# A change to a kernel

A Trainium2 kernel in Tile. Each change is traced through the code before it is run; then its result is given, and at the end why.

## The inputs

From the reference program:

~~~python
kernel_name = 'mk_decoder_preln_d1_seqx_r2_07b9dd'
~~~

The reference program's inputs, by name, type and shape:

~~~text
x: float32 [2, 2048, 512]
ctx_1024: float32 [2, 154, 512]
L0_attn_w_qkv: float32 [512, 1536]
L0_attn_proj_matrix: float32 [16, 32, 128]
L0_attn_w_out: float32 [512, 512]
L0_attn_b_out: float32 [512]
L0_xattn_Wq: float32 [512, 512]
L0_xattn_bq: float32 [512]
L0_xattn_Wk: float32 [512, 512]
L0_xattn_bk: float32 [512]
L0_xattn_Wv: float32 [512, 512]
L0_xattn_bv: float32 [512]
L0_xattn_Wo: float32 [512, 512]
L0_xattn_bo: float32 [512]
L0_ffn_router_w: float32 [512, 8]
L0_ffn_w_gate: float32 [8, 512, 256]
L0_ffn_w_up: float32 [8, 512, 256]
L0_ffn_w_down: float32 [8, 256, 512]
L0_ffn_ws_gate: float32 [512, 512]
L0_ffn_ws_up: float32 [512, 512]
L0_ffn_ws_down: float32 [512, 512]
~~~

## The kernel

This version passes the check below. Parts that the changes do not touch are left out, as marked.

~~~python
import math
from contextlib import ExitStack
import concourse.bass as bass
import concourse.tile as tile
from concourse import mybir
from concourse.masks import make_identity
from concourse._compat import with_exitstack
F32 = mybir.dt.float32
FR = mybir.dt.float32r
AF = mybir.ActivationFunctionType
ALU = mybir.AluOpType
AX = mybir.AxisListType
PSUM = bass.MemoryType.PSUM
DRAM = bass.MemoryType.DRAM
P = 128
D = 512
NC = D // P
H = 16
HD = 32
FEAT = 128
TB = 512
NT = TB // P
E = 8
TOPK = 6
F = 256
NF = F // P
LN_EPS = 1e-5
Z_EPS = 1e-8
LAG = 3
SC = 4
GROUP = 2
# ... lines 32 to 58 left out
):
    nc = tc.nc
    tokens = x.shape[0]
    nblk = tokens // TB
    bpb = nblk // batches
    keys = ctx_t.shape[1] // batches
    const = ctx.enter_context(tc.tile_pool(name="const", bufs=1))
    big = ctx.enter_context(tc.tile_pool(name="big", bufs=17))
    work = ctx.enter_context(tc.tile_pool(name="work", bufs=4))
    small = ctx.enter_context(tc.tile_pool(name="small", bufs=4))
    ps = ctx.enter_context(tc.tile_pool(name="ps", bufs=8 - SC, space=PSUM))
    sc = ctx.enter_context(tc.tile_pool(name="sc", bufs=SC, space=PSUM))
    dram = ctx.enter_context(tc.tile_pool(name="dram", bufs=1, space=DRAM))
    summed_up = ctx.enter_context(ExitStack())
    rows = ctx.enter_context(ExitStack())
    rowp = rows.enter_context(tc.tile_pool(name="rowp", bufs=1, side="right"))
    kvp = summed_up.enter_context(tc.tile_pool(name="kvp", bufs=4, side="right"))
    attending = ctx.enter_context(ExitStack())
    early = attending.enter_context(tc.tile_pool(name="early", bufs=5))
    ident = const.tile([P, P], F32, name="ident")
    make_identity(nc, ident)
    power = const.tile([P, 1], F32, name="power")
    nc.gpsimd.memset(power, -0.5)
    ones = const.tile([P, HD], F32, name="ones")
    nc.gpsimd.memset(ones, 1.0)
    def chunked(w):
        return w.rearrange("(c p) n -> p c n", p=P)
    def bank(name):
        return ps.tile([P, 512], F32, tag="ps", name=name)
    def eight(shape, dtype, name):
        return big.tile(shape, dtype, tag="b8", name=name)
    def half(name, dtype=F32):
        return work.tile([P, 512], dtype, tag="kp", name=name, bufs=9)
    def pair_of(name, n=TB):
        return work.tile([P, 2, n], FR, tag="hl", name=name, bufs=4)
    def tile_of(d, b, t):
        at = b * TB + t * P
        return d[at : at + P, :]
    def load_row(d, name):
        row = rowp.tile([P, D], F32, tag="row", name=name)
        nc.sync.dma_start(out=row, in_=d.to_broadcast([P, D]))
        return row
    def low(dst, src, hi, eng=None):
        (eng or nc.vector).tensor_tensor(dst, src, hi.bitcast(F32), ALU.subtract)
    def load_weight(w, name):
        raw = eight([P, NC, w.shape[1]], F32, f"raw_{name}")
        for k in range(NC):
            nc.sync.dma_start(out=raw[:, k], in_=w[k * P : (k + 1) * P, :])
        return [raw[:, k] for k in range(NC)]
# ... lines 108 to 121 left out
    TERMS = ((0, 0), (1, 0), (0, 1))
    def product(dst, pairs):
        todo = [(a[i], b[j]) for a, b in pairs for i, j in TERMS]
        for n, (a, b) in enumerate(todo):
            nc.tensor.matmul(dst, lhsT=a, rhs=b, start=n == 0, stop=n == len(todo) - 1)
            yield
    def project(dst, w, col, src):
        return product(
            dst,
            [
                (
                    (w[0][:, k, col : col + P], w[1][:, k, col : col + P]),
                    (src[0][:, k, :], src[1][:, k, :]),
                )
                for k in range(NC)
            ],
        )
    def times(dst, src, t, w):
        rows = slice(t * P, (t + 1) * P)
        return product(
            dst,
            [
                ((src[0][:, k, rows], src[1][:, k, rows]), (w[0][:, k, :], w[1][:, k, :]))
                for k in range(w[0].shape[1])
            ],
        )
    class Dense:
        def __init__(self):
            self.waiting = []
            self.timed = []
        def add(self, *parts):
            self.waiting += parts
        def after(self, n, do):
            self.timed.append([n, do])
        def tick(self):
            for timer in self.timed:
                timer[0] -= 1
            due = [t for t in self.timed if t[0] <= 0]
            self.timed = [t for t in self.timed if t[0] > 0]
            for _, do in due:
                do()
        def fill(self, n=None):
            while (self.waiting or self.timed) and (n is None or n > 0):
                if self.waiting:
                    try:
                        next(self.waiting[0])
                    except StopIteration:
                        self.waiting.pop(0)
                        continue
                self.tick()
                n = n and n - 1
        def run(self):
            while self.waiting:
                self.fill(1)
        def until(self, made, key):
            while key not in made:
                self.fill(1)
    dense = Dense()
    class Columns:
        first = True
        def batch(self):
            self.first = True
        def matmul(self, *args, **kw):
            ins = nc.tensor.matmul(*args, **kw)
            tc.keep_in_program_order(ins)
    columns = Columns()
    def fl(k, f):
        return int((k + 1) * f + 1e-6) - int(k * f + 1e-6)
    def normalize(xs, name, xn=None, pinned=False):
        xn = xs if xn is None else xn
        st = small.tile([P, 6], F32, tag="st", name=f"st_{name}")
        mv = small.tile([P, 2], F32, tag="mv", name=f"mv_{name}")
        sd = small.tile([P, 1], F32, tag="sd", name=f"sd_{name}")
        rs = small.tile([P, 1], F32, tag="rs", name=f"rs_{name}")
# ... lines 196 to 204 left out
    def transposed(xn, xt, t, name):
        pt = ps.tile([P, NC, P], F32, tag="ps", name=f"pt_{name}")
        for c in range(NC):
            nc.tensor.transpose(pt[:, c, :], xn[:, c * P : (c + 1) * P], ident)
        rows = slice(t * P, (t + 1) * P)
        nc.scalar.copy(xt[0][:, :, rows], pt)
        low(xt[1][:, :, rows], pt, xt[0][:, :, rows])
    def layernorm(d, b, at, xts, name, loaded=None):
        made = {}
        def values(t):
            if t == 0:
                xts[b] = new_xt(f"{name}{b}")
            tile = load_tile(d, at, t, f"{name}{b}_") if loaded is None else loaded[:, t]
            made[t] = normalize(tile, f"{name}{b}_{t}")
            yield from ()
        def turn(t):
            transposed(made.pop(t), xts[b], t, f"{name}{b}_{t}")
            yield
            yield
        return [values(t) for t in range(NT)], [turn(t) for t in range(NT)]
    def new_xt(name):
        return [eight([P, NC, TB], FR, f"{n}_{name}") for n in ("xh", "xl")]
    def load_block(d, name):
        whole = eight([P, NT, D], F32, name)
        nc.gpsimd.dma_start(out=whole, in_=d.rearrange("(t p) d -> p t d", p=P))
        return whole
    def load_tile(d, b, t, name):
        xs = work.tile([P, D], F32, tag="xs", name=f"xs{name}{b}_{t}", bufs=5)
        nc.sync.dma_start(out=xs, in_=tile_of(d, b, t))
        return xs
    def stack(dst, d, parts=(0, 1, 0)):
        for r, part in enumerate(parts):
            nc.sync.dma_start(
                out=dst[r * HD : (r + 1) * HD].bitcast(F32),
                in_=d[part].rearrange("(h d) n -> d h n", d=HD),
            )
    def store_pair(d, hl):
        nc.sync.dma_start(out=d.rearrange("r p n -> p r n"), in_=hl.bitcast(F32))
    open_early = [True]
    def out_tile(name, src, dst, row, parts, w):
        if open_early:
            xs = early.tile([P, D], F32, tag="eq", name=f"xr_{name}")
        else:
            xs = work.tile([P, D], F32, tag="xs", name=f"xr_{name}", bufs=5)
        nc.sync.dma_start(out=xs, in_=src)
        nc.gpsimd.tensor_tensor(xs, xs, row, ALU.add)
        po = bank(f"po_{name}")
        yield from product(po, [(part, (w[0][:, c, :], w[1][:, c, :])) for c, part in enumerate(parts)])
        nc.vector.tensor_tensor(xs, xs, po, ALU.add)
        dense.after(8, lambda: nc.sync.dma_start(out=dst, in_=xs))
    x1 = [dram.tile([TB, D], F32, name=f"x1_{b}") for b in range(nblk)]
    x2 = [dram.tile([TB, D], F32, name=f"x2_{b}") for b in range(nblk)]
# ... lines 257 to 266 left out
    for t in range(NT):
        pt = ps.tile([P, NC, P], F32, tag="ps", name=f"pt_a0_{t}")
# ... lines 269 to 285 left out
    qd = [[dram.tile([2, P, TB], F32, name=f"qd{b}_{c}") for c in range(NC)] for b in range(nblk)]
    stks, vas, kps = {}, {}, {}
    def to_heads(hl, d, src):
        nc.scalar.copy(hl[:, 0], src)
        low(hl[:, 1], src, hl[:, 0])
        store_pair(d, hl)
    def features(src, name, e=None):
        e = half(f"e_{name}") if e is None else e
        nc.scalar.activation(e, src, AF.Relu, scale=-1.0)
        nc.scalar.activation(e, e, AF.Exp, scale=-1.0)
        nc.vector.scalar_tensor_tensor(e, src, 0.0, e, ALU.max, ALU.add)
        return e
    def key_chunk(b, c):
        pk = bank(f"pk{b}_{c}")
        yield from project(pk, wk, c * P, xts[b])
        kd = dram.tile([2, P, TB], F32, tag=f"kd{c}", name=f"kd{b}_{c}", bufs=2)
        to_heads(pair_of(f"khl{b}_{c}"), kd, pk)
        def read():
            stks[b, c] = eight([3 * HD, 4, TB], FR, f"kst{b}_{c}")
            stack(stks[b, c], kd)
        dense.after(8, read)
    def value_tile(b, t):
        if t == 0:
            vas[b] = eight([P, NT, D], F32, f"va{b}")
        pv = bank(f"pv{b}_{t}")
        yield from times(pv, xts[b], t, wv)
        nc.scalar.copy(vas[b][:, t], pv)
    def query_chunk(b, c):
        pq = bank(f"pq{b}_{c}")
        yield from project(pq, wq, c * P, xts[b])
        to_heads(pair_of(f"qhl{b}_{c}"), qd[b][c], pq)
    def key_features(b, c, t):
        if (b % bpb, c, t) == (0, 0, 0):
            bt = b // bpb
            kaccs.append(eight([P, H * FEAT], F32, f"kacc{bt}"))
            nc.gpsimd.memset(kaccs[bt], 0.0)
        rows = slice(t * P, (t + 1) * P)
        pp = sc.tile([P, 4, FEAT], F32, tag="sc", name=f"pp{b}_{c}_{t}")
        for h in range(4):
            head = slice((4 * c + h) * FEAT, (4 * c + h + 1) * FEAT)
            nc.tensor.matmul(
                pp[:, h], lhsT=stks[b, c][:, h, rows], rhs=pst[:, head], start=True, stop=True
            )
        kp = features(pp.rearrange("p h f -> p (h f)"), f"k{b}_{c}_{t}")
        acc = kaccs[b // bpb][:, c * 512 : (c + 1) * 512]
        nc.gpsimd.tensor_tensor(acc, acc, kp, ALU.add)
        kps[b, c, t] = kp
    def key_values(b, c, t):
        bt = b // bpb
        if len(pkvs) == bt:
            pkvs.append(ps.tile([P, NC, FEAT], F32, tag="ps", name=f"pkv{bt}"))
            made_kv.append(0)
        kp = kps.pop((b, c, t))
        for h in range(4):
            col = (4 * c + h) * HD
            columns.matmul(
                pkvs[bt][h * HD : (h + 1) * HD, c, :],
                lhsT=vas[b][:, t, col : col + HD],
                rhs=kp[:, h * FEAT : (h + 1) * FEAT],
                start=made_kv[bt] == 0,
                stop=b % bpb == bpb - 1 and t == NT - 1,
                skip_group_check=True,
            )
        made_kv[bt] += 1
        if made_kv[bt] == bpb * NC * NT:
            summary(bt)
    def summary(bt):
        kvt = work.tile([P, NC, FEAT], F32, tag="kp", name=f"kvt{bt}", bufs=9)
        nc.vector.tensor_copy(kvt, pkvs[bt])
        pt = ps.tile([P, NC, P], F32, tag="ps", name=f"ptkv{bt}")
        for c in range(NC):
            nc.tensor.transpose(pt[:, c, :], kvt[:, c, :], ident)
        kvs.append(kvp.tile([P, H, HD], F32, tag="kv", name=f"kv{bt}"))
        nc.vector.tensor_copy(
            kvs[bt].rearrange("p h d -> p (h d)"), pt.rearrange("p c n -> p (c n)")
        )
        ksz = kvp.tile([P, NC, 4, HD], F32, tag="kv", name=f"ksz{bt}")
        nc.gpsimd.memset(ksz, 0.0)
        kszs.append(ksz)
        pks = bank(f"pks{bt}")
        for c in range(NC):
            nc.tensor.matmul(
                pks[c * HD : (c + 1) * HD, :],
                lhsT=ones,
                rhs=kaccs[bt][:, c * 512 : (c + 1) * 512],
                start=True,
                stop=True,
            )
        ks = half(f"ks{bt}")
        nc.vector.tensor_copy(ks, pks)
        dense.fill(0)
        pt = ps.tile([P, 4, P], F32, tag="ps", name=f"ptks{bt}")
        for h in range(4):
            nc.tensor.transpose(pt[:, h, :], ks[:, h * FEAT : (h + 1) * FEAT], ident)
        for c in range(NC):
            nc.vector.tensor_copy(ksz[:, c, :, c : c + 1], pt[:, :, c * HD : c * HD + 1])
    for b in range(nblk):
        ln, tr = layernorm(x, b + 1, b + 1, xts, "a") if b + 1 < nblk else ([], [])
        dense.add(key_chunk(b, 0), value_tile(b, 0), value_tile(b, 1), key_chunk(b, 1))
        dense.add(value_tile(b, 2), *ln[:1], value_tile(b, 3), *ln[1:2], key_chunk(b, 2), *ln[2:3])
        dense.add(*tr[:1], query_chunk(b, 0), *ln[3:], *tr[1:2], key_chunk(b, 3))
        dense.add(*tr[2:3], query_chunk(b, 1), *tr[3:], query_chunk(b, 2), query_chunk(b, 3))
    qsts, qps, pds, nums, numd, zrs, zds, ats = {}, {}, {}, {}, {}, {}, {}, {}
    def load_queries(b, c):
        qsts[b, c] = eight([3 * HD, 4, TB], FR, f"qst{b}_{c}")
        stack(qsts[b, c], qd[b][c])
    def query_features(b, c, h):
        head = slice((4 * c + h) * FEAT, (4 * c + h + 1) * FEAT)
        pp = sc.tile([P, TB], F32, tag="sc", name=f"pqp{b}_{c}_{h}")
        nc.tensor.matmul(pp, lhsT=pst[:, head], rhs=qsts[b, c][:, h, :], start=True, stop=True)
        e = None
        if b < bpb and h:
            e = early.tile([P, TB], F32, tag="eq", name=f"eq{b}_{c}_{h}")
        qps[b, c, h] = features(pp, f"q{b}_{c}_{h}", e)
    def numerators(b, c):
        if c == 0:
            if b < bpb:
                numd[b] = dram.tile([P, NC, TB], F32, name=f"numd{b}")
            else:
                nums[b] = eight([P, NC, TB], F32, f"num{b}")
        pn = bank(f"pn{b}_{c}")
        for h in (3, 2, 1, 0):
            columns.matmul(
                pn[h * HD : (h + 1) * HD, :],
                lhsT=kvs[b // bpb][:, 4 * c + h, :],
                rhs=qps[b, c, h],
                start=True,
                stop=True,
            )
        if b < bpb:
            num = half(f"num{b}_{c}")
            nc.vector.tensor_copy(num, pn)
            dense.after(8, lambda: nc.sync.dma_start(out=numd[b][:, c], in_=num))
        else:
            nc.vector.tensor_copy(nums[b][:, c], pn)
    def denominators(b, c):
        if c == 0:
            pds[b] = bank(f"pd{b}")
        for h in range(4):
            columns.matmul(
                pds[b][h * HD : (h + 1) * HD, :],
                lhsT=kszs[b // bpb][:, c, h, :],
                rhs=qps.pop((b, c, h)),
                start=c == 0,
                stop=c == NC - 1,
                skip_group_check=True,
            )
        if c == NC - 1:
            reciprocals(b, pds.pop(b))
    def reciprocals(b, pd):
        den = half(f"den{b}")
        nc.vector.tensor_scalar(den, pd, Z_EPS, None, ALU.add)
        dd = dram.tile([4, NC, TB], F32, name=f"dd{b}")
        for h in range(4):
            nc.sync.dma_start(out=dd[h], in_=den[h * HD : h * HD + NC, :])
        z = small.tile([P, H * TB // P], F32, tag="z", name=f"z{b}", bufs=1)
        flat = "h c n -> (h c n)"
        zd = dram.tile([4, NC, TB], F32, name=f"zd{b}")
        def turned():
            nc.sync.dma_start(out=z, in_=dd.rearrange(flat).rearrange("(p n) -> p n", p=P))
        def stored():
            tc.keep_in_program_order(nc.vector.reciprocal(z, z))
            nc.sync.dma_start(out=zd.rearrange(flat).rearrange("(p n) -> p n", p=P), in_=z)
        dense.after(10, turned)
        dense.after(60 if b < bpb - 1 else 26 if b < nblk - 1 else 24, stored)
        zds[b] = zd
    def load_numerators(b):
        nums[b] = eight([P, NC, TB], F32, f"num{b}")
        nc.gpsimd.dma_start(out=nums[b], in_=numd[b])
    def load_reciprocals(b, c):
        two = pair_of(f"zr{b}_{c}").bitcast(F32)
        for h in range(4):
            nc.sync.dma_start(
                out=two[h * HD : (h + 1) * HD],
                in_=zds[b][h : h + 1, c : c + 2].to_broadcast([HD, 2, TB]),
            )
        for i in range(2):
            zrs[b, c + i] = two[:, i]
    def attended(b, c):
        if c == 0:
            ats[b] = [eight([P, NC, TB], FR, f"at{b}_{i}") for i in range(2)]
        at = nums[b][:, c]
        nc.gpsimd.tensor_tensor(at, at, zrs.pop((b, c)), ALU.mult)
        nc.scalar.copy(ats[b][0][:, c], at)
        low(ats[b][1][:, c], at, ats[b][0][:, c])
    def attention_out(b, t):
        if not 0 <= b < nblk:
            return
        rows = slice(t * P, (t + 1) * P)
        hi, lo = ats[b]
        parts = [(hi[:, c, rows], lo[:, c, rows]) for c in range(NC)]
        yield from out_tile(f"a{b}_{t}", tile_of(x, b, t), tile_of(x1[b], 0, t), bout, parts, wout)
    def attention_outs(b):
        return [attention_out(b, t) for t in range(NT)]
    scale = 1.0 / math.sqrt(HD)
    heads_rows = 4 * keys
    nj = -(-heads_rows // P)
    pairs = []
    for h in range(4):
        for j in range(nj):
            first, last = max(h * keys, j * P), min((h + 1) * keys, (j + 1) * P)
            if first < last:
                pairs.append((h, j, first - j * P, last - j * P, first - h * keys))
    order = sorted(range(len(pairs)), key=lambda i: ([p[0] for p in pairs[:i]].count(pairs[i][0]), i))
    nkeys = batches * keys
    bq_sb = const.tile([P, NC], F32, name="bq_sb")
    bk_sb = const.tile([P, NC], F32, name="bk_sb")
    nc.sync.dma_start(out=bq_sb, in_=bq)
    nc.sync.dma_start(out=bk_sb, in_=bk)
    ckd = [dram.tile([2, P, nkeys], F32, name=f"ckd{c}") for c in range(NC)]
    vd = [dram.tile([keys, D], F32, name=f"vd{bt}") for bt in range(batches)]
    ct = []
    def context_load():
        craw = eight([P, NC, nkeys], F32, "craw")
        nc.sync.dma_start(out=craw, in_=chunked(ctx_t))
        for i in range(2):
            ct.append(eight([P, NC, nkeys], FR, f"ct{i}"))
        nc.scalar.copy(ct[0], craw)
        low(ct[1], craw, ct[0], nc.gpsimd)
    def context_key(c, w):
        pk = bank(f"xpk{c}")[:, :nkeys]
        yield from project(pk, w, c * P, ct)
        kf = half(f"kf{c}")[:, :nkeys]
        nc.vector.tensor_scalar(kf, pk, bk_sb[:, c : c + 1], scale, ALU.add, ALU.mult)
        hl = pair_of(f"xkhl{c}", nkeys)
        nc.scalar.copy(hl[:, 0], kf)
        low(hl[:, 1], kf, hl[:, 0])
        store_pair(ckd[c], hl)
    def context_value(bt, first, w, row):
        n = min(P, keys - first)
        at = bt * keys + first
        pv = bank(f"xpv{bt}_{first}")
        yield from product(
            pv[:n, :],
            [
                (
                    (ct[0][:, k, at : at + n], ct[1][:, k, at : at + n]),
                    (w[0][:, k, :], w[1][:, k, :]),
                )
                for k in range(NC)
            ],
        )
        v = half(f"v{bt}_{first}")
        nc.vector.tensor_tensor(v[:n], pv[:n, :], row[:n], ALU.add)
        nc.sync.dma_start(out=vd[bt][first : first + n], in_=v[:n])
    ksts, vbds = {}, {}
    def load_keys(bt, c):
        ksts[bt, c] = res.tile([3 * HD, 4, keys], FR, tag="keys", name=f"xkst{bt}_{c}", bufs=4)
        for r, part in enumerate((0, 0, 1)):
            nc.gpsimd.dma_start(
                out=ksts[bt, c][r * HD : (r + 1) * HD].bitcast(F32),
                in_=ckd[c][part].rearrange("(h d) n -> d h n", d=HD)[
                    :, :, bt * keys : (bt + 1) * keys
                ],
            )
    def load_values(bt):
        vbd = vbp.tile([P, NC, len(pairs), HD], F32, tag="vbd", name=f"vbd{bt}")
        nc.gpsimd.memset(vbd, 0.0)
        for i, (h, _, r0, r1, key) in enumerate(pairs):
            nc.sync.dma_start(
                out=vbd[r0:r1, :, i, :],
                in_=vd[bt][key : key + r1 - r0].rearrange("k (c h d) -> k c h d", c=NC, h=4)[
                    :, :, h, :
                ],
            )
        vbds[bt] = vbd
    qts, xsts, es, atts, cxs, xs1 = {}, {}, {}, {}, {}, {}
    def cross_query(b, c):
        if b >= nblk:
            return
        pq = bank(f"xpq{b}_{c}")
        yield from project(pq, xwq, c * P, qts[b])
        hl = pair_of(f"xhl{b}_{c}")
        bias = bq_sb[:, c : c + 1]
        nc.scalar.activation(hl[:, 0], pq, AF.Identity, bias=bias)
        nc.vector.scalar_tensor_tensor(
            hl[:, 1], pq, bias, hl[:, 0].bitcast(F32), ALU.add, ALU.subtract
        )
        d = dram.tile([2, P, TB], F32, tag=f"xqd{c}", name=f"xqd{b}_{c}", bufs=2)
        store_pair(d, hl)
        def read():
            xsts[b, c] = eight([3 * HD, 4, TB], FR, f"xst{b}_{c}")
            stack(xsts[b, c], d)
        dense.after(30 if b > 1 else 18, read)
    def scores(b, c, t):
        name = f"{b}_{c}_{t}"
        bt = b // bpb
        nb = small.tile([P, 4], F32, tag="nb", name=f"nb{name}")
        sm = small.tile([P, 4], F32, tag="sm", name=f"sm{name}")
        e = work.tile([P, 4, keys], F32, tag="kp", name=f"xe{name}", bufs=9)
        for g in range(2):
            two = slice(2 * g, 2 * g + 2)
            psc = sc.tile([P, 2, keys], F32, tag="sc", name=f"psc{name}_{g}")
            for i in range(2):
                h = 2 * g + i
                nc.tensor.matmul(
                    psc[:, i],
                    lhsT=xsts[b, c][:, h, t * P : (t + 1) * P],
                    rhs=ksts[bt, c][:, h, :],
                    start=True,
                    stop=True,
                )
            nc.vector.tensor_reduce(nb[:, two], psc, AX.X, ALU.max, negate=True)
            for i in range(2):
                h = 2 * g + i
                nc.scalar.activation(
                    e[:, h, :], psc[:, i], AF.Exp, bias=nb[:, h : h + 1],
                    accum_out=sm[:, h : h + 1],
                )
        nc.vector.reciprocal(sm, sm)
        nc.gpsimd.tensor_tensor(e, e, sm.unsqueeze(2).to_broadcast([P, 4, keys]), ALU.mult)
        es[b, c, t] = e.rearrange("p h k -> p (h k)")
    def turn(b, c, t):
        whole = nj - 1
        left = heads_rows - whole * P
        if t == 0:
            atts[b, c] = (
                eight([P, whole, TB], F32, f"att{b}_{c}"),
                half(f"rest{b}_{c}"),
                ps.tile([P, NT, P], F32, tag="ps", name=f"tail{b}_{c}"),
            )
        e = es.pop((b, c, t))
        att, rest, tail = atts[b, c]
        pt = ps.tile([P, whole, P], F32, tag="ps", name=f"xpt{b}_{c}_{t}")
        for j in range(whole):
# ... lines 611 to 618 left out
    def values(b, c):
        if c == 0:
            cxs[b] = [eight([P, NC, TB], FR, f"cx{b}_{i}") for i in range(2)]
        att, rest, _ = atts.pop((b, c))
        pc = bank(f"pc{b}_{c}")
        seen = [0] * 4
        for i in order:
# ... lines 626 to 628 left out
            nc.tensor.matmul(
                pc[h * HD : (h + 1) * HD, :],
                lhsT=vbds[b // bpb][:n, c, i, :],
                rhs=att[:, j, :] if j < nj - 1 else rest[:n],
                start=seen[h] == 0,
# ... lines 634 to 639 left out
    def cross_out(b, t):
        if b < 0:
            return
        hi, lo = cxs[b]
        rows = slice(t * P, (t + 1) * P)
        parts = [(hi[:, c, rows], lo[:, c, rows]) for c in range(NC)]
        yield from out_tile(f"x{b}_{t}", tile_of(x1[b], 0, t), tile_of(x2[b], 0, t), bor, parts, xwo)
# ... lines 647 to 650 left out
    rw = const.tile([P, NC, HD], F32, name="rw")
    nc.gpsimd.memset(rw, 0.0)
    nc.sync.dma_start(out=rw[:, :, :E], in_=chunked(router_w))
    before = const.tile([P, E, E], F32, name="before")
# ... lines 655 to 665 left out
    xn2 = {b: dram.tile([TB, D], F32, name=f"xn2_{b}") for b in range(GROUP, nblk)}
    def expert_ahead(b):
        made = {}
        def values(t):
            if b < GROUP:
                made[t] = normalize(load_tile(x2[b], 0, t, f"f{b}_"), f"f{b}_{t}")
            else:
                made[t] = load_tile(xn2[b], 0, t, f"f{b}_")
            yield from ()
        def turn(t):
            if t == 0:
                raws[b] = eight([P, NC, TB], F32, f"xt{b}")
            pt = sc.tile([P, NC, P], F32, tag="sc", name=f"ptf{b}_{t}")
            xn = made.pop(t)
            for c in range(NC):
                nc.tensor.transpose(pt[:, c, :], xn[:, c * P : (c + 1) * P], ident)
            nc.scalar.copy(raws[b][:, :, t * P : (t + 1) * P], pt)
            yield
            yield
            if t == NT - 1 and b > 1 and b % GROUP == GROUP - 1:
                dense.after(16, lambda: route(b - b % GROUP))
        return [values(t) for t in range(NT)], [turn(t) for t in range(NT)]
    def normalize_ahead(b, t):
        xs = normalize(load_tile(x2[b], 0, t, f"n{b}_"), f"n{b}_{t}")
        dense.after(8, lambda: nc.sync.dma_start(out=tile_of(xn2[b], 0, t), in_=xs))
        yield from ()
    def route(b):
        ls = []
        for j in range(GROUP):
            pl = sc.tile([P, TB], F32, tag="sc", name=f"pl{b + j}")
# ... lines 696 to 705 left out
            nc.scalar.copy(ls[j], pl)
        dense.after(14, lambda: turn_scores(b, ls))
    def turn_scores(b, ls):
        lg = little("lg", b)
        for j in range(GROUP):
            pr = sc.tile([P, NT, NC, HD], F32, tag="sc", name=f"pr{b + j}")
# ... lines 712 to 721 left out
        m = small.tile([P, GROUP * NT], F32, tag="m", name=f"m{b}", bufs=1)
# ... lines 723 to 725 left out
        nc.scalar.activation(s, s, AF.Exp)
        dense.after(14, lambda: rank(b, s, m))
    wide = [P, GROUP * NT, E]
    def little(tag, b):
        return small.tile(wide, F32, tag=tag, name=f"{tag}{b}", bufs=1)
    def rank(b, s, m):
        two = small.tile(wide, F32, tag="gates", bufs=2, name=f"gates{b}")
# ... lines 733 to 746 left out
        def chosen():
            nc.vector.tensor_reduce(rk, gt, AX.X, ALU.add)
            nc.vector.scalar_tensor_tensor(two, rk, float(TOPK), s, ALU.is_lt, ALU.mult)
            for j in range(GROUP):
                gates[b + j] = two[:, j * NT : (j + 1) * NT]
                if b >= GROUP:
                    dense.after(14 + 14 * j, lambda at=b + j: store_gates(at))
        dense.after(14, chosen)
    gated = {g: dram.tile([E, GROUP, TB], F32, name=f"gated{g}") for g in range(GROUP, nblk, GROUP)}
    def store_gates(b):
        pgt = sc.tile([P, NT, P], F32, tag="sc", name=f"pgt{b}")
        for t in range(NT):
            nc.tensor.transpose(pgt[:E, t, :], gates[b][:, t, :], ident)
        gt = half(f"gt{b}")
        nc.scalar.copy(gt[:E], pgt[:E].rearrange("e t n -> e (t n)"))
        g = b - b % GROUP
        nc.sync.dma_start(out=gated[g][:, b - g, :], in_=gt[:E])
# ... lines 764 to 766 left out
    NP = 7
    KH = NC // 2
    quarter = [P, 2, KH, P]
    DH = D // 2
    LAST = len(todo3) - 1
    wdl = dram.tile([P, 2, NF, D], F32, name="wdl")
    ORDER = (0, 1, 5, 6, 2, 3, 4)
    wds = [dram.tile([P, NP, 2, DH], F32, name=f"wds{u}") for u in range(len(units))]
    wqs = [
        [dram.tile([P, 2, 2, 2, KH, P], F32, name=f"wqs{u}_{j}") for j in range(4)]
# ... lines 777 to 780 left out
    def load_unit(n):
# ... lines 782 to 787 left out
        if n:
            rawd = late.tile([P, NF, D], F32, tag="rd", name=f"rd{n}", bufs=1)
# ... lines 790 to 793 left out
    def summed(a, b, op, name, shape, eager):
        s = half(name)
        s = s.rearrange("p (g k n) -> p g k n", g=2, k=KH) if len(shape) == 4 else s
        if eager:
            nc.vector.tensor_tensor(s, a, b, op)
        else:
            held(nc.gpsimd.tensor_tensor(s, a, b, op))
        return s
    def prepare(n, j):
# ... lines 803 to 813 left out
        else:
# ... lines 815 to 829 left out
            else:
                ops = [summed(a[0][1], sums.pop(n)[1], ALU.subtract, f"s4_{n}", quarter, not n)]
            for o, src in enumerate(ops):
                nc.scalar.copy(pair[:, o, 0], src)
                low(pair[:, o, 1], src, pair[:, o, 0], nc.gpsimd if n and o else nc.vector)
            many = len(ops)
            dense.after(
                8,
                lambda: nc.sync.dma_start(out=wqs[u][j][:, :many], in_=pair[:, :many].bitcast(F32)),
            )
        if j == 2 and n < len(units):
# ... lines 841 to 844 left out
            def store():
                for s, (h, f) in ((0, (0, 0)), (1, (0, 1)), (4, (1, 1))):
                    nc.sync.dma_start(
                        out=wds[u][:, ORDER.index(s)],
                        in_=wd[:, :, f, h * DH : (h + 1) * DH].bitcast(F32),
                    )
            dense.after(12, store)
            if u == todo3[LAST][1]:
                dense.after(12, lambda: nc.sync.dma_start(out=wdl, in_=wd.bitcast(F32)))
        yield from ()
    def down_sums(n):
        rawd = wraw.pop(n)[1]
        a = [[rawd[:, f, h * DH : (h + 1) * DH] for f in range(NF)] for h in range(2)]
        one, two = (half(f"ds{n}_{i}").rearrange("p (s n) -> p s n", s=2) for i in range(2))
        def total(dst, x, y, op):
            nc.gpsimd.tensor_tensor(dst, x, y, op)
# ... lines 861 to 868 left out
        def store():
            for i in range(2):
                at = 2 + 2 * i
                nc.sync.dma_start(out=wds[n][:, at : at + 2], in_=pair[:, i].bitcast(F32))
        dense.after(10, store)
        yield from ()
    t2s = {}
# ... lines 876 to 892 left out
    def tokens_part(g, s):
        lo, hi = slice(0, KH), slice(KH, NC)
        xop = xops[g, s] = eight([P, 2, KH, TB], FR, f"xo{g}_{s}")
        if s == 2:
            src = t2s.pop(g)
        else:
            src = raws[g + (s in (3, 6))][:, hi if s in (1, 4, 6) else lo]
        nc.scalar.copy(xop[:, 0], src)
        low(xop[:, 1], src, xop[:, 0])
        yield from ()
    def tokens_parts(g, parts):
        return [
            token_difference(g, "abcd".index(x)) if x in "abcd" else tokens_part(g, int(x))
            for x in parts
        ]
    def products(n):
        g = todo3[n][0][0]
        banks, s1, u2, u3 = [None] * 2, [None] * 2, [None] * 2, [None] * 2
        def part(s):
            w, xop = wops.pop((n, s)), xops[g, s]
            first = s in (0, 2, 5)
            for i in range(2):
# ... lines 915 to 947 left out
    def activated(n, i, f, dst, gate, up):
        nc.scalar.activation(dst, gate, AF.Silu)
        nc.vector.tensor_tensor(dst, dst, up, ALU.mult)
        if len(units) <= n < LAST:
            hidden(n, i, f, dst)
            return
        pair = pair_of(f"hp{n}_{i}_{f}")
        nc.scalar.copy(pair[:, 0], dst)
        low(pair[:, 1], dst, pair[:, 0], nc.gpsimd if i else nc.vector)
        hts[n, i, f] = pair[:, 0], pair[:, 1]
    hraw, hops, grows, dops, sumaccs = {}, {}, {}, {}, {}
    def load_gates(n):
        if len(units) <= n < len(todo3) and units[todo3[n][1]][3] is not None:
            group, e = todo3[n]
            grows[n] = []
            for j in range(GROUP):
                row = work.tile([P, TB], F32, tag="xs", name=f"gr{n}_{j}", bufs=5)
                nc.sync.dma_start(
                    out=row, in_=gated[group[0]][e : e + 1, j, :].to_broadcast([P, TB])
                )
                grows[n].append(row)
    def split(dst, src, eng):
        nc.scalar.copy(dst[0], src)
        low(dst[1], src, dst[0], eng)
    def hidden(n, i, f, h):
# ... lines 973 to 975 left out
        if (f, i) != (0, 1):
# ... lines 977 to 980 left out
            return
        b11, b12, b21, b22 = (hraw.pop((n, f, i)) for f, i in ((0, 0), (0, 1), (1, 0), (1, 1)))
        eng = [nc.vector if k in [] else nc.gpsimd for k in range(4)]
        eng[0].tensor_tensor(b11, b12, b11, ALU.subtract)
# ... lines 985 to 993 left out
    def load_down(n, half):
        if n == LAST:
            wdown[n] = eight([P, 2, NF, D], FR, f"wd{n}")
            nc.sync.dma_start(out=wdown[n].bitcast(F32), in_=wdl)
            return
        d = eight([P, 4 - half, 2, DH], FR, f"wdo{n}_{half}")
        nc.sync.dma_start(
            out=d.bitcast(F32), in_=wds[todo3[n][1]][:, 4 * half : min(NP, 4 * half + 4)]
        )
        for k in range(4 - half):
            dops[n, ORDER[4 * half + k]] = d[:, k]
    def down_products(n):
# ... lines 1006 to 1008 left out
        def part(s):
            if s == 0 and u == 0:
                for j in range(2):
                    sumaccs[g, j] = late.tile([P, 2, 2, TB], F32, tag="acc", name=f"sum{g}_{j}", bufs=2)
                sumaccs[g] = late.tile([P, 2, TB], F32, tag="rd", name=f"sum{g}", bufs=1)
            w, t = dops.pop((n, s)), hops.pop((n, s))
            new = s in (0, 5, 2)
            for i in range(2):
                if new:
                    banks[i] = sc.tile([P, TB], F32, tag="sc", name=f"pf{n}_{s}_{i}")
# ... lines 1019 to 1045 left out
    def finished(g, j):
        b = g + j
        xb = []
        def part(t):
# ... lines 1050 to 1052 left out
            pt = sc.tile([P, NC, P], F32, tag="sc", name=f"pto{b}_{t}")
# ... lines 1054 to 1066 left out
    def load_accs(group):
        for b in group:
            accs[b] = late.tile([P, NT, D], F32, tag="acc", name=f"acc{b}", bufs=2)
            for t in range(NT):
                nc.sync.dma_start(out=accs[b][:, t, :], in_=tile_of(x2[b], 0, t))
        yield from ()
    def down(n, i):
        group, u = todo3[n]
        b = group[i]
        e = units[u][3]
        wd = wdown[n]
        pairs = [hts.pop((n, i, f)) for f in range(NF)]
        for t in range(NT):
            rows = slice(t * P, (t + 1) * P)
            pf = sc.tile([P, D], F32, tag="sc", name=f"pf{u}_{b}_{t}")
            yield from product(
                pf,
                [
                    ((s[0][:, rows], s[1][:, rows]), (wd[:, 0, f, :], wd[:, 1, f, :]))
                    for f, s in enumerate(pairs)
                ],
            )
            acc = accs[b][:, t, :]
            if e is None:
                nc.vector.tensor_tensor(acc, acc, pf, ALU.add)
            else:
                nc.vector.scalar_tensor_tensor(
                    acc, pf, gates[b][:, t, e : e + 1], acc, ALU.mult, ALU.add
                )
            if u == len(units) - 1:
                nc.sync.dma_start(out=tile_of(out, b, t), in_=acc)
    todo = []
    chunks = [(b, c) for b in range(nblk) for c in range(NC)]
    shift = 2
    per = NC * NT
    def query_step(m):
        at, h = divmod(m, 4)
        if at < bpb * NC:
            if h == 0 and at + 1 < bpb * NC:
                load_queries(*chunks[at + 1])
            query_features(*chunks[at], h)
    def sums_step(m):
        columns.batch()
        ready = len(todo) if m >= (nblk - bpb) * per - shift else len(todo) - LAG + 1
        for i in reversed(range(ready)):
            key_values(*todo.pop(i))
        at, h = divmod(m, 4)
        if m >= 0 and at and h == 3:
            numerators(*chunks[at - 1])
            denominators(*chunks[at - 1])
    for n in range(nblk * per):
        b, c, t = n // per, n // NT % NC, n % NT
        dense.fill(58 if n == 0 else fl(n, 9.25) if n < 32 else fl(n, 9.5))
        if (b, c, t) == (nblk - 1, 0, 0):
            context_load()
        if (b, c, t) == (nblk - 1, 1, 0):
            xwk = split_weight(wk_t, "xwk")
            dense.add(*(context_key(i, xwk) for i in range(NC)))
        if (b, c, t) == (nblk - 1, 2, 0):
            xwv = split_weight(wv_t, "xwv")
            bvr = half("bvr")
            nc.sync.dma_start(out=bvr, in_=bv.to_broadcast([P, D]))
            for bt in range(batches):
                dense.add(*(context_value(bt, at, xwv, bvr) for at in range(0, keys, P)))
        if (b, c, t) == (nblk - 1, 3, 0):
            load_numerators(0)
            load_reciprocals(0, 0)
            bout = load_row(b_out, "bout")
        dense.until(stks, (b, c))
        key_features(b, c, t)
        todo.append((b, c, t))
        m = n - bpb * per - shift
        if m == -4:
            load_queries(0, 0)
        if m >= 0:
            query_step(m)
        if n % 2 and len(todo) > LAG:
            sums_step(m)
    for m in range((nblk - bpb) * per - shift, (nblk - bpb) * per + NT):
        dense.fill(5)
        query_step(m)
        if m % 2:
            sums_step(m)
        if m % 4 == 1:
            load_queries(*chunks[bpb * NC])
    wout = split_weight(w_out, "wout")
    steps = chunks[bpb * NC :]
    ahead = {n: ((n - 1) // 2, (n - 1) % 2 * 2) for n in range(1, 13)}
    for n in range(len(steps) + 1):
        if n < len(steps):
            b, c = steps[n]
            if n + 1 < len(steps):
                load_queries(*steps[n + 1])
        if n + 1 in ahead:
            load_reciprocals(*ahead[n + 1])
        if n >= len(steps) - 1:
            load_reciprocals(nblk - 2, 2 * (n - len(steps) + 1))
        if n == len(steps) - 1:
            ln, tr = layernorm(x1[1], 1, 0, qts, "x")
            dense.add(*ln[:3])
            ln = ln[3:]
        if n == 7:
            ln, tr = layernorm(x1[0], 0, 0, qts, "x")
            dense.add(*ln[:3])
            ln = ln[3:]
        if n == 8:
            dense.add(*tr[:1], *ln, *tr[1:])
        if n == 11:
            dense.add(*(cross_query(0, i) for i in range(NC)))
        for i in range(2):
            if n < len(steps):
                query_features(b, c, 2 * i)
                query_features(b, c, 2 * i + 1)
            dense.fill(fl(2 * n + i, 13 if n < 12 else 14))
            if n in ahead:
                attended(ahead[n][0], ahead[n][1] + i)
                if ahead[n][1] and i:
                    whole = ahead[n][0]
                    if whole < nblk - 2:
                        dense.add(*attention_outs(whole))
                    if whole + 1 < bpb:
                        load_numerators(whole + 1)
            if n and i:
                columns.batch()
                numerators(*steps[n - 1])
                denominators(*steps[n - 1])
        if n == 10:
            xwq = split_weight(wq_t, "xwq")
        if n == 11:
            open_early.clear()
            attending.close()
            res = attending.enter_context(tc.tile_pool(name="res", bufs=1))
            for i in range(NC):
                load_keys(0, i)
    summed_up.close()
    vbp = attending.enter_context(tc.tile_pool(name="vbp", bufs=1, side="right"))
    steps = [(b, c, t) for b in range(nblk) for c in range(NC) for t in range(NT)]
    for n in range(len(steps) + LAG + 1):
        if n < len(steps):
            b, c, t = steps[n]
            k = NT * c + t
            dense.until(xsts, (b, c))
            scores(b, c, t)
            if b == 0:
                if k == 0:
                    load_values(0)
                if k < 2:
                    attended(nblk - 2, 2 * k)
                    attended(nblk - 2, 2 * k + 1)
                if k in (NC - 1 + 0, NC + 1 + 0):
                    load_reciprocals(nblk - 1, k - 0 - NC + 1)
                if NC + 0 <= k < 2 * NC + 0:
                    attended(nblk - 1, k - NC - 0)
                if k == 8:
                    bor = load_row(bo, "bor")
                    xwo = split_weight(wo_t, "xwo")
            if b == 0 and k == 0:
                outs = [[attention_out(nblk - i, t) for t in range(NT)] for i in (2, 1)]
                new = [cross_query(1, i) for i in range(NC)]
                kinds = {"L": ln, "a": outs[0], "T": tr, "b": outs[1], "q": new}
                dense.add(*(kinds[x].pop(0) for x in "TLTTTqaqaaaqbqbbb"))
            if k == LAG + 0 and b:
                outs = [cross_out(b - 1, i) for i in range(NT)]
                new = [cross_query(b + 1, i) for i in range(NC)]
                if b + 1 < nblk:
                    ln, tr = layernorm(x1[b + 1], b + 1, 0, qts, "x", xs1.pop(b + 1))
                    kinds = {"L": ln, "o": outs, "T": tr, "q": new}
                    dense.add(*(kinds[x].pop(0) for x in "LLLoTLTTToqoqoqq"))
                else:
                    dense.add(outs[0], tr[0], ln[3], outs[1], *tr[1:])
            if b == nblk - 1 and k == 1:
                ln, tr = expert_ahead(0)
                dense.add(*ln[:3])
                load_unit(0)
            if b == nblk - 1 and k == 9:
                ln, tr = expert_ahead(1)
                ready = products(0)
                dense.add(prepare(0, 0), *ln[:3], tokens_part(0, 0), tokens_part(0, 1))
                dense.add(tr[0], ready[0], ln[3], *tr[1:], ready[1], *outs[2:])
            dense.fill(fl(k, 9.5 if b == 0 else 7.75 if b < nblk - 1 else 5.5))
            if k == 8 and b + 2 < nblk:
                xs1[b + 2] = load_block(x1[b + 2], f"x1_{b + 2}")
            if b % bpb == bpb - 1 and b + 1 < nblk and c > 0 and t == 1:
                load_keys(b // bpb + 1, c - 1)
            if b % bpb == 0 and b and k == 0:
                load_keys(b // bpb, NC - 1)
        if LAG <= n < len(steps) + LAG:
            turn(*steps[n - LAG])
        if n > LAG:
            b, c, t = steps[n - LAG - 1]
            if t == NT - 1:
                values(b, c)
                if c == NC - 1 and (b + 1) % bpb == 0 and b + 1 < nblk:
                    load_values((b + 1) // bpb)
    def routed(b):
        route(b)
        yield from ()
    outs = [cross_out(nblk - 1, t) for t in range(NT)]
    dense.add(outs[0], routed(0), outs[1], prepare(0, 1), *tokens_parts(0, "abc2"), outs[2])
    dense.add(*tokens_parts(0, "d3"), outs[3], ready[2])
    dense.fill()
    attending.close()
    rows.close()
    late = ctx.enter_context(tc.tile_pool(name="late", bufs=2))
    uses = []
    for n in range(len(units), len(todo3) + 1):
        before_it = n - 1 >= len(units)
        if n < len(todo3):
            uses.append((n, "w", 0))
        if before_it:
            uses.append((n, "d", 0))
        if n < len(todo3):
            uses += [(n, "w", 1), (n, "w", 2)]
        if before_it and n <= LAST:
            uses.append((n, "d", 1))
        if n < len(todo3):
            uses.append((n, "w", 3))
    loaded = [0]
    def load_until(n, kind, j, more):
        if (n, kind, j) not in uses:
            return
        upto = min(uses.index((n, kind, j)) + 1 + more, len(uses))
        while loaded[0] < upto:
            m, k, i = uses[loaded[0]]
            loaded[0] += 1
            if k == "w":
                yield from prepare(m, i)
            else:
                load_down(m - 1, i)
        yield from ()
    places = [
        {1: "0", 3: "a1", 4: "b", 5: "c2d", 7: "3", 8: "4", 9: "5", 10: "6"},
        {1: "0", 2: "1", 3: "abc2", 4: "d3", 5: "4", 6: "5", 7: "6"},
    ]
    MORE = 3
    for n, (group, u) in enumerate(todo3):
        early_group = n < len(units)
        g = group[0]
        more = group[-1] + 1 < nblk
        ahead = [[], []]
        if u == len(units) - 2 and more:
            ahead = [expert_ahead(b) for b in range(group[-1] + 1, group[-1] + 3)]
        parts = products(n) if n else ready
        downs = [[] for _ in range(NP)]
        if n > len(units):
            downs = [[d] for d in down_products(n - 1)]
        if u == 1 and n > len(units) + 1:
            f0, f1 = finished(g - GROUP, 0), finished(g - GROUP, 1)
            downs[0] = f0[:2] + downs[0] + f0[2:]
            downs[1] = f1[:2] + downs[1] + f1[2:]
        if n == LAST:
            f0, f1 = finished(g, 0), finished(g, 1)
            d = downs
            downs = [d[0], d[1], d[2], d[3] + d[4], d[5] + d[6], f0, f1]
        for s, part in enumerate(parts):
            if not early_group:
                if s % 2 == 0:
                    dense.add(load_until(n, "w", s // 2, MORE))
            if n or s > 2:
                dense.add(part)
            if not early_group:
                if s in (0, 4):
                    dense.add(load_until(n, "d", s // 4, MORE))
                dense.add(*downs[s])
            if u == len(units) - 1 and more and s in places[early_group]:
                dense.add(*tokens_parts(group[-1] + 1, places[early_group][s]))
            if u == 0 and n and NP + s in places[n == len(units)]:
                dense.add(*tokens_parts(g, places[n == len(units)][NP + s]))
            if not n and s == 0:
                dense.add(prepare(0, 2), *(tokens_part(0, i) for i in (4, 5, 6)), prepare(0, 3))
            if not n and s == 5:
                dense.add(down_sums(0))
            if s == 1 and n and n <= len(units):
                dense.add(down(n - 1, 1))
            if s == 1 and not n:
                dense.add(load_accs(group))
            at = u - 1 if s == 3 else NT + 2 if s == 6 and u == 5 else -1
            at += s == 3 and u > 6
            if more and 0 <= at < GROUP * NT and u < len(units) - 2:
                dense.add(normalize_ahead(group[-1] + 1 + at // NT, at % NT))
            if ahead[0]:
                (ln, tr), (ln2, tr2) = ahead
                todo = (ln, [], tr[:2], tr[2:] + ln2, [], tr2[:2], tr2[2:])
                dense.add(*todo[s])
            if s % 2 and n + 1 < len(units):
                dense.add(prepare(n + 1, s // 2))
            if s == 5 and n + 1 == len(units):
                dense.add(load_until(n + 1, "w", 0, MORE))
        if n + 1 < len(units):
            dense.add(prepare(n + 1, 3), down_sums(n + 1))
        if early_group:
            dense.add(down(n, 0))
        if not n:
            load_unit(1)
        dense.run()
        load_gates(n + 1)
        load_unit(n + 2)
    dense.add(load_until(LAST + 1, "d", 0, 0), down(LAST, 0), down(LAST, 1))
    dense.fill()
def kernel(
    x,
    ctx_1024,
    L0_attn_w_qkv,
    L0_attn_proj_matrix,
    L0_attn_w_out,
    L0_attn_b_out,
    L0_xattn_Wq,
    L0_xattn_bq,
    L0_xattn_Wk,
    L0_xattn_bk,
    L0_xattn_Wv,
    L0_xattn_bv,
    L0_xattn_Wo,
    L0_xattn_bo,
    L0_ffn_router_w,
    L0_ffn_w_gate,
    L0_ffn_w_up,
    L0_ffn_w_down,
    L0_ffn_ws_gate,
    L0_ffn_ws_up,
    L0_ffn_ws_down,
):
# ... lines 1389 to 1391 left out
    def arr(a):
        return np.ascontiguousarray(np.asarray(a))
    def transposed(a):
        return np.ascontiguousarray(np.asarray(a).T)
# ... lines 1396 to 1422 left out
    for name, a in given.items():
        arrays[f"in_{name}"] = a
        aps[name] = nc.dram_tensor(f"in_{name}", a.shape, F32, kind="ExternalInput").ap()
    out = nc.dram_tensor("out_0", (batches * seq, d), F32, kind="ExternalOutput").ap()
# ... lines 1427 to 1431 left out
~~~

## The check

Each version is built for the chip and then run in the instruction-level simulator with its race detector on. The run must end, and the outputs must be finite and agree with the reference within bounds. A version can fail by a data race, a semaphore race, a deadlock, NaN or inf, wrong values, a read of memory that it has not written, or a refusal by the build. The simulator fills memory that was never written with NaN and refuses most reads of bytes that still belong to an earlier tile. Tile gives a tile its slot at its first write; tiles of one tag take their slots in the order in which the code first writes them, while other ready work may be reordered; a deadlock over slots is found when the kernel is built.

## Change 1, to the kernel above

~~~diff
--- before.py
+++ after.py
@@ -447,7 +447,7 @@
             tc.keep_in_program_order(nc.vector.reciprocal(z, z))
             nc.sync.dma_start(out=zd.rearrange(flat).rearrange("(p n) -> p n", p=P), in_=z)
         dense.after(10, turned)
-        dense.after(60 if b < bpb - 1 else 26 if b < nblk - 1 else 24, stored)
+        dense.after(60 if b < bpb - 1 else 40 if b < nblk - 1 else 24, stored)
         zds[b] = zd
     def load_numerators(b):
         nums[b] = eight([P, NC, TB], F32, f"num{b}")
@@ -1224,7 +1224,7 @@
                 outs = [[attention_out(nblk - i, t) for t in range(NT)] for i in (2, 1)]
                 new = [cross_query(1, i) for i in range(NC)]
                 kinds = {"L": ln, "a": outs[0], "T": tr, "b": outs[1], "q": new}
-                dense.add(*(kinds[x].pop(0) for x in "TLTTTqaqaaaqbqbbb"))
+                dense.add(*(kinds[x].pop(0) for x in "TLTTTqaaaaqqqbbbb"))
             if k == LAG + 0 and b:
                 outs = [cross_out(b - 1, i) for i in range(NT)]
                 new = [cross_query(b + 1, i) for i in range(NC)]
~~~

### Trace

1. Hunks in order.
 - Hunk 1, `reciprocals`: the delay of `stored` for blocks with `bpb - 1 <= b < nblk - 1` goes from 26 to 40 ticks. It touches `z` (tag "z", bufs=1) and the DRAM tile `zd{b}`, read by `load_reciprocals`.
 - Hunk 2: the add order goes from "TLTTTqaqaaaqbqbbb" to "TLTTTqaaaaqqqbbbb". It touches tags "hl", "xs", "b8", "ps", and the generators `cross_query(1, ·)` and `attention_out`.

2. Sizes. `ahead` covers n = 1..12, thus blocks 0..5. The tail calls `load_reciprocals(nblk - 2, ...)` for the next block, so nblk = 8. With two batches bpb = 4, which fits the delays: `steps = chunks[16:]` has 16 entries, and the loop runs n = 0..16. Hunk 1 therefore concerns blocks 3, 4, 5 and 6.

3. What a tick is. `fill(n)` counts one per yielded `next`, or one per turn with only timers left, and calls `tick` each time; a `StopIteration` costs nothing. `fl(k, 13)` is exactly 13. One trip with n < 12 makes two fills, 26 ticks. Trips from 12 on make 28.

4. Who writes `zd{b}`? Only `stored`, with `nc.sync.dma_start(out=zd..., in_=z)`. The reader is `in_=zds[b][h : h + 1, c : c + 2].to_broadcast(...)`. `zds[b] = zd` is set at once, so a reader issued too early raises no Python KeyError.

5. Block 3. Its last denominators come in `sums_step` at m = 67, the last trip of the preceding loop. The first reader is issued at the top of n = 6, where `ahead[7]` is (3, 0). Between them lie 6 × 26 = 156 ticks, above 40. Closed.

6. Block 4. `denominators(*steps[n - 1])` with c = 3 falls at n = 4, i = 1, after that trip's last fill. The reader `ahead[9]` = (4, 0) is issued at the top of n = 8. Trips 5, 6 and 7 give 78 ticks. Closed.

7. Block 6. Denominators fall at n = 12, i = 1; the reader is at the top of n = 15. Trips 13 and 14 give 56 ticks. Closed. Block 7 keeps 24.

8. Block 5. Denominators fall at n = 8, i = 1, again after the last fill of that trip, so the timer starts at 40. Trip 9 fills 13 + 13 = 26 ticks, leaving 14. At the top of n = 10, `if n + 1 in ahead: load_reciprocals(*ahead[n + 1])` takes `ahead[11]` = (5, 0). Does another call tick in between? At n = 8 and 9 only `dense.add`, `load_queries`, `query_features`, `attended`, `numerators` and `load_numerators` appear; none fills. `split_weight` at n = 10 comes after the load. With the old 26 the timer reached zero on the last tick of trip 9, exactly in time.

9. So with 40 the four DMAs of `load_reciprocals(5, 0)` are written into the program before any write of `zd5`. Could Tile's dependency tracking put the write first? It follows program-order accesses: a read traced before the write has no earlier writer to wait for, and the later store would be ordered after the read. `zd5` is a fresh tile with its own name in `dram`, so no earlier tile supplies valid reciprocals. The read takes never-written bytes, which would be NaN if let through to `attended(5, 0)`.
 - The write then comes on tick 40, in the second fill of n = 10, before `load_reciprocals(5, 2)` at n = 11. Only chunks 0 and 1 are hit.

10. Hunk 2, counts: both strings hold four T, one L, four q, four a and four b, so every `pop(0)` succeeds. Does `a` start before `ats[6]` is whole? Four T make 8 ticks, then one q makes 12, so `a` starts about tick 20. `attended(6, ·)` finishes at k = 1, before that fill, with 9 ticks passed. Closed.

11. Does `b` start before `ats[7]` is whole? It starts after eight 12-yield parts, near tick 104; formerly seven, near 92. `attended(7, 3)` is issued at k = 7, after about 76 ticks or fewer. Closed. The last q ends near 104 with 18 more for `read`, and `dense.until(xsts, (b, c))` guards block 1. Slot turnover of "hl" between three consecutive q's and the `zr7` pairs has no visible cycle: each pair's readers are already queued or follow within a few ticks.

12. Weighing: the reordering appears sound. The delay makes block 5's first reciprocal load precede its only writer on every schedule. The forecast is a refusal for reading memory never written; NaN downstream would be the alternative label, since the unwritten bytes are met first.

Verdict before the run: it reads memory that it has not written, or goes out of bounds (chance of passing: 3 in 100).

### Result

The version produced NaN or inf.

~~~text
NonfiniteError: zd5_6066 has 32768 nan elements, 100%
~~~

## Trying a fix

Steps 8 and 9 found it: `zd5_6066` is block 5's `zd`, and 32768 is one head's [32, 2, 512] broadcast read, wholly unwritten. Only block 5 must store within 26 ticks; exempting it keeps 40 for blocks 3, 4 and 6, and the reordered adds.

~~~diff
--- before.py
+++ after.py
@@ -448,5 +448,5 @@
             nc.sync.dma_start(out=zd.rearrange(flat).rearrange("(p n) -> p n", p=P), in_=z)
         dense.after(10, turned)
-        dense.after(60 if b < bpb - 1 else 40 if b < nblk - 1 else 24, stored)
+        dense.after(60 if b < bpb - 1 else 24 if b == nblk - 1 else 26 if b == nblk - 3 else 40, stored)
         zds[b] = zd
     def load_numerators(b):
~~~

Block 5's store is again issued on the last of trip 9's 26 ticks, ahead of the load at the top of n = 10. Blocks 3, 4 and 6 have 156, 78 and 56 ticks for their 40, and block 7 keeps 24. No tile is added. The remaining risk is the new add order: later `xst1` first writes in the shared "b8" slots, or a pair of tag "hl", might close a slot cycle. The total of 152 ticks is unchanged, so a pass is likely. Chance of passing: 84 in 100.

The patched version passed the check.

The pass confirms that block 5's store at 26 ticks cures the fault, and that the new add order holds together with 40 ticks for blocks 3, 4 and 6; neither was run alone. The patched version was not run on a chip. The patch adds no needless order. It gives up the longer delay for block 5, whose slack stays zero; its load at the top of n = 10 is the other place to mend.

## Why change 1 failed

The rule is the code's: a deferred closure that writes must be traced before the reader of what it writes, because Tile follows program order. Before the change the delay of 26 expired on the last tick before block 5's load, so the store was traced first. By that code a chip would be harmed too: the loads would take whatever DRAM held, and `attended(5, 0)` and `attended(5, 1)` would multiply by it. Not run.

The trace in hindsight. Step 8 decided it. Its count and those of steps 5 to 7 recount correctly. Its list of the "only" calls at n = 8 and 9 is wrong: it leaves out `load_reciprocals` and `denominators`, and `load_numerators` is not reached there, because `whole + 1 < bpb` is false at n = 8 and `ahead[9][1]` is 0 at n = 9. None of these fills, so the count stands.

Step 12 is false in "a refusal for reading memory never written": the run reported a NonfiniteError. Step 9 had named a NaN if the read were let through to `attended(5, 0)`; the message names `zd5` itself.

Step 11's "hl" claim, "no visible cycle", was not counted out, but both versions were built, and a deadlock over slots is found at the build. The patched version keeps the new add order and passed, which bears out step 12's view of the reordering for this check. No second fault showed.

To carry over. When the delay of a deferred write is lengthened, its reader is moved earlier or the fills between them are shortened, count the ticks from where the timer is set to the first traced reader for each block it covers; the tightest block here had no slack at 26.
